# A change to a kernel

A Trainium2 kernel in raw Bass. Each change is traced through the code before it is run; then its result is given, and at the end why.

## The inputs

From the reference program:

~~~python
kernel_name = 'mk_recurrent_d1_jaxref_r8_241f96'
_drawn_inputs = setup_inputs
def setup_inputs(seed: int=0):
    np.random.seed(seed)
    _w = jnp.asarray
    def _L0_attn_setup():
        import jax, jax.numpy as jnp
        import numpy as np
        H = 512
        D = H // 4
        key = jax.random.key(seed)
        k1, k2, k3, k4, k5 = jax.random.split(key, 5)
        x = jax.random.normal(k1, (4, 512, H), dtype=jnp.float32)
        s_in = 1.0 / np.sqrt(H)
        Wqkv = jax.random.normal(k2, (H, 3 * D), dtype=jnp.float32) * s_in
        bqkv = jax.random.normal(k3, (3 * D,), dtype=jnp.float32) * 0.01
        Wo = jax.random.normal(k4, (D, H), dtype=jnp.float32) * (1.0 / np.sqrt(D))
        bo = jax.random.normal(k5, (H,), dtype=jnp.float32) * 0.01
        return {'x': x, 'Wqkv': Wqkv, 'bqkv': bqkv, 'Wo': Wo, 'bo': bo}
    _L0_attn_in = _L0_attn_setup()
    def _L0_ffn_setup():
        import jax, jax.numpy as jnp
        import numpy as np
        H = 512
        I = 1792
        G = 128
        def dequant(q, s, g=G):
            O, In = q.shape
            return (q.reshape(O, In // g, g).astype(s.dtype) * s[:, :, None]).reshape(O, In)
        key = jax.random.key(seed)
        ks = jax.random.split(key, 7)
        x = jax.random.normal(ks[0], (2, 256, H), dtype=jnp.float32)
        def mk_qlinear(kq, ksc, out_d, in_d):
            q = jax.random.randint(kq, (out_d, in_d), -8, 8, dtype=jnp.int32)
            s = jax.random.uniform(ksc, (out_d, in_d // G), dtype=jnp.float32, minval=0.005, maxval=0.02)
            return (q, s)
        gate_q, gate_s = mk_qlinear(ks[1], ks[2], I, H)
        up_q, up_s = mk_qlinear(ks[3], ks[4], I, H)
        down_q, down_s = mk_qlinear(ks[5], ks[6], H, I)
        return {'x': x, 'gate_q': gate_q, 'gate_s': gate_s, 'up_q': up_q, 'up_s': up_s, 'down_q': down_q, 'down_s': down_s}
    _L0_ffn_in = _L0_ffn_setup()
    _d = {'L0_attn_x': _L0_attn_in['x'], 'L0_attn_Wqkv': _L0_attn_in['Wqkv'], 'L0_attn_bqkv': _L0_attn_in['bqkv'], 'L0_attn_Wo': _L0_attn_in['Wo'], 'L0_attn_bo': _L0_attn_in['bo'], 'L0_ffn_gate_q': _L0_ffn_in['gate_q'], 'L0_ffn_gate_s': _L0_ffn_in['gate_s'], 'L0_ffn_up_q': _L0_ffn_in['up_q'], 'L0_ffn_up_s': _L0_ffn_in['up_s'], 'L0_ffn_down_q': _L0_ffn_in['down_q'], 'L0_ffn_down_s': _L0_ffn_in['down_s']}
    _x0 = _d['L0_attn_x']
    _d['L0_attn_x'] = jax.random.normal(jax.random.fold_in(jax.random.key(seed), 1), (1, 2048, 512), dtype=_x0.dtype)
    del _x0
    return _d
def setup_inputs(seed=0):
    import zlib
    import numpy as np
    out = dict(_drawn_inputs(seed))
    spreads = {}
    factors = {'L0_attn_bo': 2.688}
    for name, (base, spread) in spreads.items():
        noise = np.random.default_rng([zlib.crc32(name.encode()), seed]).standard_normal(out[name].shape)
        drawn = base * np.exp(spread * noise) if base else spread * noise
        out[name] = jnp.asarray(drawn.astype(out[name].dtype))
    for name, factor in factors.items():
        out[name] = (out[name] * factor).astype(out[name].dtype)
    return out
~~~

## The kernel

This version passes the check below. Parts that the changes do not touch are left out, as marked.

~~~python
from contextlib import ExitStack
import concourse.bass as bass
from concourse import mybir
F32 = mybir.dt.float32
F16 = mybir.dt.float16
BF16 = mybir.dt.bfloat16
I32 = mybir.dt.int32
ALU = mybir.AluOpType
ACT = mybir.ActivationFunctionType
AX_X = mybir.AxisListType.X
AX_XY = mybir.AxisListType.XY
ABSMAX = bass.bass_isa.ReduceOp.absmax
P = 128
ROWS = 2048
HID = 512
D = HID // 4
INNER = 1792
LN_EPS = 1e-5
HT = HID // P
OT = INNER // P
RT = ROWS // P
CHUNK = 512
NC = ROWS // CHUNK
TPC = CHUNK // P
HALF = 1024
NH = ROWS // HALF
X_EXP = 11
X_SCALE = float(2 ** X_EXP)
PROB_EXP = 8
SHIFT_EXP = 22
# ... lines 31 to 33 left out
SCALE_BITS = float((127 + 14 + 127) << 23)
INVERSE_BITS = float((127 + 127) << 23)
FULL = [("g", 0), ("u", 0), ("y", 0), ("g", 1), ("u", 1), ("y", 1),
        ("g", 2), ("u", 2), ("y", 2), ("g", 3), ("u", 3), ("y", 3)]
OPEN = [x for x in FULL if x[0] != "y"]
ACT_DRAINS = [("g", 0), ("u", 0), ("y", 1), ("y", 2), ("y", 3)]
DVE_DRAINS = [x for x in FULL if x not in ACT_DRAINS]
RING = 4
STEPS = NH * OT
MAX_ITEMS = [2, 2, 2, 1, 1, 1, 1, 2, 2, 2, 0, 0, 0, 0, 0, 0]
SHIFT_AT = 10
INVERT_AT = 4
OUT_AT = 12
LAG = 3
def before(step, of, opening):
    if isinstance(step, int) and step <= 2:
        return opening * step
    return (step - 2) * of + 2 * opening
def slot_of(step, at):
    if isinstance(step, int) and step < 2:
        return (step * len(OPEN) + at + 2) % (RING - 1)
    return at % RING
def products_before(step):
    return before(step, len(FULL), len(OPEN))
def act_drains_before(step):
    return before(step, len(ACT_DRAINS), 2)
def dve_drains_before(step):
    return before(step, len(DVE_DRAINS), 6)
def build(nc, x, xT, wqkv, bqkv, wo, bo, gate_q, gate_s, up_q, up_s, down_q, down_s, outT):
    ctx = ExitStack()
    with ctx:
        def sb(name, shape, dt, scope=ctx):
            return scope.enter_context(nc.sbuf_tensor(name, shape, dt))
        def pb(name, shape, dt, scope=ctx):
            return scope.enter_context(nc.psum_tensor(name, shape, dt))
        def sem(name):
            return ctx.enter_context(nc.semaphore(name))
# ... lines 71 to 92 left out
        fit = sb("fit", [P, 4], F32)
# ... lines 94 to 98 left out
        x_rows = sb("x_rows", [P, RT, HID], F32, rows_scope)
# ... lines 100 to 108 left out
        wo16 = sb("wo16", [P, 2, HID], F16, late)
# ... lines 110 to 123 left out
        xn16 = sb("xn16", [P, 2 * TPC, 2, HID], F16, early)
        kept = ExitStack()
        sb("over_wo16_max", [P, 1024 + 64], F16, kept)
        wqkv16 = sb("wqkv16", [P, 2, HT, 3 * D], F16, kept)
        wqkv32 = sb("wqkv32", [P, HT, 3 * D], F32, kept)
        wo32 = sb("wo32", [P, HID], F32, kept)
        qkv32 = sb("qkv32", [P, 3, CHUNK], F32, kept)
        bn6 = sb("bn6", [P, RT, 6], F32, kept)
        mean_var = sb("mean_var", [P, RT, 2], F32, kept)
# ... lines 133 to 138 left out
        x_mul = sb("x_mul", [P, RT], F32, kept)
        x_add = sb("x_add", [P, RT], F32, kept)
# ... lines 141 to 160 left out
        tail_ps = pb("tail_ps", [P, CHUNK], F32, attps)
        attps.close()
        ffn_ps = pb("ffn_ps", [P, RING, 2, CHUNK], F32)
        names = """x_landed weights_landed wo_landed scales_landed residual_landed int4_landed
            out_stored identity_zeroed identity_ready consts_ready absmax_ready absmax_spread
            scales_ready scaled_w w16_hi w16_ready wo16_hi
            var_ready std_ready moments_done moments_ready xn32_ready xn_hi_ready xn_lo_ready
            xn_transposed xn_stored q_product k_product v_product qkv32_ready qkv_hi_ready
            qkv_lo_ready max_product max_reduced max_done max_moved shift_ready score_product
            exp32_done exp16_done p_lo_ready pv_product p_summed sum_hi_ready sum_split sum_spread
            sum_inverted o_copied o_scaled o32_ready o_hi_ready o_lo_ready attn_product attn_stored
            dve_small ysum_zeroed ffn_product act_drained dve_drained silu_done h_ready h_hi_ready
            h_lo_ready y_added final_silu final_scaled final_ready""".split()
        s = {n: sem(n) for n in names}
        def first(n):
            return isinstance(n, int) and n == 0
        block = ctx.enter_context(nc.Block())
        @block.sync
        def _(sp):
            xv = x.rearrange("(t p) h -> p t h", p=P)
            for c in range(NC):
                if c:
                    sp.wait_ge(s["x_landed"], 16 * c)
                sp.dma_start(x_rows[:, c * TPC:(c + 1) * TPC, :],
                             xv[:, c * TPC:(c + 1) * TPC, :]).then_inc(s["x_landed"], 16)
            xTv = xT.rearrange("(j p) r -> p j r", p=P)
            outv = outT.rearrange("(j p) r -> p j r", p=P)
            sp.wait_ge(s["attn_stored"], NC * HT)
            for half in range(NH):
                rows = slice(half * HALF, (half + 1) * HALF)
                if half:
                    sp.wait_ge(s["out_stored"], 16 * half * HT)
                sp.dma_start(x_res[:], xTv[:, :, rows]).then_inc(s["residual_landed"], 16)
                for j in range(HT):
                    sp.wait_ge(s["final_ready"], half * HT + j + 1)
                    sp.dma_start(outv[:, j, rows], x_res[:, j, :]).then_inc(s["out_stored"], 16)
            sp.wait_ge(s["out_stored"], 16 * NH * HT)
        @block.gpsimd
        def _(pool):
# ... lines 200 to 209 left out
            for t in range(RT):
                if t % TPC == 0:
                    pool.wait_ge(s["moments_ready"], t // TPC + 1)
                if t >= 2 * TPC:
                    pool.wait_ge(s["xn_transposed"], t - 2 * TPC + 1)
                nc.gpsimd.tensor_scalar(xn16[:, t % (2 * TPC), 0, :], x_rows[:, t, :],
                                        x_mul[:, t:t + 1], x_add[:, t:t + 1],
                                        ALU.mult, ALU.add).then_inc(s["xn_hi_ready"], 1)
                pool.wait_ge(s["xn_hi_ready"], t + 1)
                nc.gpsimd.tensor_scalar(x_rows[:, t, :], x_rows[:, t, :],
                                        x_mul[:, t:t + 1], x_add[:, t:t + 1],
                                        ALU.mult, ALU.add).then_inc(s["xn32_ready"], 1)
            for dst, src in ((gate16, gate_q), (up16, up_q), (down16, down_q)):
                pool.dma_start(dst[:], src).then_inc(s["int4_landed"], 16)
            pool.wait_ge(s["xn_lo_ready"], RT)
            nc.gpsimd.memset(ysum[:], 0.0).then_inc(s["ysum_zeroed"], 1)
            def sum_probabilities(n):
# ... lines 227 to 238 left out
            with pool.Fori(1, NC) as n:
                sum_probabilities(n)
            def add(t, j, rows, drained):
                pool.wait_ge(s["act_drained"], drained)
                if not (isinstance(t, int) and t == 2):
                    pool.wait_ge(s["y_added"], (t - 3) * 3 + j)
                nc.gpsimd.tensor_tensor(ysum[:, j, rows], ysum[:, j, rows], y_part[:, j - 1, :],
                                        ALU.add).then_inc(s["y_added"], 1)
# ... lines 247 to 257 left out
            def final_add(half, j):
                rows = slice(half * HALF, (half + 1) * HALF)
                pool.wait_ge(s["final_scaled"], half * HT + j + 1)
                pool.wait_ge(s["residual_landed"], 16 * (half + 1))
                xr = x_res[:, j, :] if isinstance(j, int) else \
                    x_res[:, bass.ds(j, 1), :].rearrange("p a r -> p (a r)")
                ys = ysum[:, j, rows] if isinstance(j, int) else \
                    ysum[:, bass.ds(j, 1), rows].rearrange("p a r -> p (a r)")
                nc.gpsimd.tensor_tensor(xr, ys, xr, ALU.add).then_inc(s["final_ready"], 1)
# ... lines 267 to 287 left out
        def _(act):
            act.dma_start(wqkv32[:], wqkv.rearrange("(i p) f -> p i f", p=P)
                          ).then_inc(s["weights_landed"], 16)
            act.dma_start(bqkv_col[:], bqkv).then_inc(s["scales_landed"], 16)
            act.dma_start(gate_col[:], gate_s).then_inc(s["scales_landed"], 16)
            act.dma_start(up_col[:], up_s).then_inc(s["scales_landed"], 16)
            act.dma_start(wo32[:], wo).then_inc(s["wo_landed"], 16)
            act.dma_start(bo_col[:], bo).then_inc(s["scales_landed"], 16)
            act.dma_start(down_col[:], down_s).then_inc(s["scales_landed"], 16)
            def square_root(batch, tiles):
                act.wait_ge(s["var_ready"], batch + 1)
                nc.scalar.activation(std[:, tiles], var_eps[:, tiles], ACT.Sqrt
                                     ).then_inc(s["std_ready"], 1)
            def store_transposed(c, tiles):
                for t in tiles:
                    act.wait_ge(s["xn_transposed"], c * TPC + t + 1)
                    nc.scalar.activation(xnT[:, :, :, bass.ds(c * CHUNK + t * P, P)],
                                         xn_ps[:, t % 2, :, :, :], ACT.Copy
                                         ).then_inc(s["xn_stored"], 1)
            def store_qk(c):
                for i, (product, dst) in enumerate((("q_product", q16), ("k_product", k16))):
                    act.wait_ge(s[product], c + 1)
                    if not first(c):
                        act.wait_ge(s["qkv_lo_ready"], c * 3 - 2 + i)
                    args = dict(scale=qkv_unscale[:, 0:1], bias=bqkv_sc[:, i:i + 1])
                    nc.scalar.activation(dst[:, 0, bass.ds(c * CHUNK, CHUNK)], qkv_ps[:, i, :],
                                         ACT.Identity, **args).then_inc(s["qkv_hi_ready"], 1)
                    nc.scalar.activation(qkv32[:, i, :], qkv_ps[:, i, :], ACT.Identity, **args
                                         ).then_inc(s["qkv32_ready"], 1)
            def store_v(c):
                act.wait_ge(s["v_product"], c + 1)
                if not first(c):
                    act.wait_ge(s["qkv_lo_ready"], c * 3)
                nc.scalar.activation(v16[:, 0, bass.ds(c * TPC, TPC), :],
                                     qkv_ps[:, 2, :].rearrange("p (t d) -> p t d", d=D), ACT.Copy,
                                     scale=qkv_unscale[:, 0:1]).then_inc(s["qkv_hi_ready"], 1)
                nc.scalar.activation(qkv32[:, 2, :], qkv_ps[:, 2, :], ACT.Copy,
                                     scale=qkv_unscale[:, 0:1]).then_inc(s["qkv32_ready"], 1)
            square_root(0, slice(0, TPC))
            act.wait_ge(s["scaled_w"], 1)
            nc.scalar.activation(wqkv16[:, 0, :, :], wqkv32[:], ACT.Copy).then_inc(s["w16_hi"], 1)
            act.wait_ge(s["scaled_w"], 2)
            nc.scalar.activation(wo16[:, 0, :], wo32[:], ACT.Copy).then_inc(s["wo16_hi"], 1)
            square_root(1, slice(TPC, RT))
            store_transposed(0, range(TPC))
            def store_chunk(c):
                store_qk(c)
                store_transposed(c + 1, (0, 1))
                store_v(c)
                store_transposed(c + 1, (2, 3))
            store_chunk(0)
            with act.Fori(1, NC - 1) as c:
                store_chunk(c)
            store_qk(NC - 1)
            store_v(NC - 1)
            def exponentials(n, k):
                act.wait_ge(s["score_product"], n * RT + k + 1)
                if not first(n) or k >= 4:
                    act.wait_ge(s["p_lo_ready"], n * RT + k - 3)
                    if k >= 4:
                        act.wait_ge(s["p_summed"], n * (RT - 1) + max(k - 4, 1))
                    else:
                        act.wait_ge(s["p_summed"], n * (RT - 1) + k - 3)
                    act.wait_ge(s["pv_product"], n * RT + k - 3)
                nc.scalar.activation(p32[:, k % 4, :], score_ps[:, k % 4, :], ACT.Exp,
                                     scale=exp_scale[:, 0:1]).then_inc(s["exp32_done"], 1)
                nc.scalar.activation(p16[:, k % 4, 0, :], score_ps[:, k % 4, :], ACT.Exp,
                                     scale=exp_scale[:, 0:1]).then_inc(s["exp16_done"], 1)
            def copy_o(m):
                act.wait_ge(s["pv_product"], (m + 1) * RT)
                if not first(m):
                    act.wait_ge(s["o_scaled"], m)
                nc.scalar.activation(o_raw[:], o_ps[:], ACT.Copy).then_inc(s["o_copied"], 1)
            def add_v_bias(m):
                act.wait_ge(s["o_scaled"], m + 1)
                if not first(m):
                    act.wait_ge(s["o_lo_ready"], m)
                    act.wait_ge(s["attn_product"], m * HT)
                args = dict(bias=bqkv_sc[:, 2:3])
                nc.scalar.activation(o32[:], o_norm[:], ACT.Identity, **args).then_inc(s["o32_ready"], 1)
                nc.scalar.activation(o16[:, 0, :], o_norm[:], ACT.Identity, **args
                                     ).then_inc(s["o_hi_ready"], 1)
            def store_attention(m, j):
                act.wait_ge(s["attn_product"], m * HT + j + 1)
                nc.scalar.activation(attnT[:, j, bass.ds(m * CHUNK, CHUNK)], tail_ps[:], ACT.Identity,
                                     scale=attn_unscale[:, 0:1], bias=bo_col[:, j:j + 1]
                                     ).then_inc(s["attn_stored"], 1)
# ... lines 375 to 388 left out
            def drain(t, order, item, dst, scale):
                act.wait_ge(s["ffn_product"], products_before(t) + order.index(item) + 1)
                src = ffn_ps[:, slot_of(t, order.index(item)), :, :]
                nc.scalar.activation(dst.rearrange("p (a b) -> p a b", b=CHUNK), src, ACT.Copy,
                                     scale=scale).then_inc(s["act_drained"], 1)
            def start_sums(t, order, parity, tile):
                if not (isinstance(t, int) and t < 2):
                    act.wait_ge(s["h_ready"], t - 1)
                drain(t, order, ("g", 0), g32[:, parity, :], gate_dq[:, bass.ds(tile, 1), 0])
                drain(t, order, ("u", 0), u32[:, parity, :], up_dq[:, bass.ds(tile, 1), 0])
            def silu_of(t, parity):
                act.wait_ge(s["dve_drained"], dve_drains_before(t + 1) - 1)
                if not first(t):
                    act.wait_ge(s["h_ready"], t)
                nc.scalar.activation(silu32[:], g32[:, parity, :], ACT.Silu).then_inc(s["silu_done"], 1)
            def h_hi(t, parity):
                act.wait_ge(s["h_ready"], t + 1)
                if not (isinstance(t, int) and t < 2):
                    act.wait_ge(s["ffn_product"], products_before(t + 1))
                nc.scalar.activation(h16[:, parity, 0, :], h32[:, parity, :], ACT.Copy
                                     ).then_inc(s["h_hi_ready"], 1)
            def y_drain(t, order, tile, j):
                if not (isinstance(t, int) and t == 2):
                    act.wait_ge(s["y_added"], (t - 3) * 3 + j)
                drain(t, order, ("y", j), y_part[:, j - 1, :], down_dq[:, j, bass.ds(tile, 1)])
            def ffn_step(t, parity, tile, y_tile):
                start_sums(t, FULL, parity, tile)
                y_drain(t, FULL, y_tile, 1)
                h_hi(t - 1, 1 - parity)
                y_drain(t, FULL, y_tile, 2)
                silu_of(t, parity)
                y_drain(t, FULL, y_tile, 3)
            def final_silu(half, j):
                rows = slice(half * HALF, (half + 1) * HALF)
                nc.scalar.activation(ysum[:, bass.ds(j, 1), rows], ysum[:, bass.ds(j, 1), rows],
                                     ACT.Silu).then_inc(s["final_silu"], 1)
# ... lines 425 to 463 left out
        def _(dve):
            small = [0]
            def chain(op):
                small[0] += 1
                op.then_inc(s["dve_small"], 1)
                dve.wait_ge(s["dve_small"], small[0])
            def moments(batch, chunks):
                tiles = slice(chunks[0] * TPC, (chunks[-1] + 1) * TPC)
                for c in chunks:
                    dve.wait_ge(s["x_landed"], c * 16 + 16)
                    for t in range(c * TPC, (c + 1) * TPC):
                        last = nc.vector.bn_stats(bn6[:, t, :], x_rows[:, t, :])
                chain(last)
                for t in range(tiles.start, tiles.stop):
                    last = nc.vector.bn_aggr(mean_var[:, t, :], bn6[:, t, :])
                chain(last)
                nc.vector.tensor_scalar(var_eps[:, tiles], mean_var[:, tiles, 1], LN_EPS, None, ALU.add
                                        ).then_inc(s["var_ready"], 1)
                dve.wait_ge(s["std_ready"], batch + 1)
                chain(nc.vector.reciprocal(rstd0[:, tiles], std[:, tiles]))
                chain(nc.vector.tensor_tensor(newton[:, tiles], var_eps[:, tiles], rstd0[:, tiles],
                                              ALU.mult))
                chain(nc.vector.tensor_tensor(newton2[:, tiles], newton[:, tiles], rstd0[:, tiles],
                                              ALU.mult))
                chain(nc.vector.tensor_scalar(newton3[:, tiles], newton2[:, tiles], -0.5 * X_SCALE,
                                              1.5 * X_SCALE, ALU.mult, ALU.add))
                chain(nc.vector.tensor_tensor(x_mul[:, tiles], newton3[:, tiles], rstd0[:, tiles],
                                              ALU.mult))
                nc.vector.scalar_tensor_tensor(x_add[:, tiles], mean_var[:, tiles, 0], -1.0,
                                               x_mul[:, tiles], ALU.mult, ALU.mult
                                               ).then_inc(s["moments_ready"], len(chunks))
            def split_xn(c):
                for t in range(TPC):
                    dve.wait_ge(s["xn32_ready"], c * TPC + t + 1)
                    nc.vector.tensor_tensor(xn16[:, (c * TPC + t) % (2 * TPC), 1, :],
                                            x_rows[:, c * TPC + t, :],
                                            xn16[:, (c * TPC + t) % (2 * TPC), 0, :],
                                            ALU.subtract).then_inc(s["xn_lo_ready"], 1)
            def split_qk(c):
                for i, dst in enumerate((q16, k16)):
                    dve.wait_ge(s["qkv32_ready"], c * 3 + i + 1)
                    nc.vector.tensor_tensor(dst[:, 1, bass.ds(c * CHUNK, CHUNK)], qkv32[:, i, :],
                                            dst[:, 0, bass.ds(c * CHUNK, CHUNK)],
                                            ALU.subtract).then_inc(s["qkv_lo_ready"], 1)
            def split_v(c):
                dve.wait_ge(s["qkv32_ready"], c * 3 + 3)
                nc.vector.tensor_tensor(v16[:, 1, bass.ds(c * TPC, TPC), :],
                                        qkv32[:, 2, :].rearrange("p (t d) -> p t d", d=D),
                                        v16[:, 0, bass.ds(c * TPC, TPC), :],
                                        ALU.subtract).then_inc(s["qkv_lo_ready"], 1)
            def reduce_scores(n, item):
                dve.wait_ge(s["max_product"], n * RT + item + 1)
                nc.vector.reduce_max(max_parts[:, item % 4, item // 4:item // 4 + 1],
                                     max_ps[:, item % 2, :], AX_X).then_inc(s["max_reduced"], 1)
            dve.wait_ge(s["weights_landed"], 16)
            nc.vector.reduce_max(absmax[:, 0:1], wqkv32[:], AX_XY, apply_absolute_value=True)
            dve.wait_ge(s["wo_landed"], 16)
            nc.vector.reduce_max(absmax[:, 1:2], wo32[:], AX_X, apply_absolute_value=True)
            dve.wait_ge(s["scales_landed"], 5 * 16)
            nc.vector.reduce_max(absmax[:, 2:3], bqkv_col[:], AX_X, apply_absolute_value=True)
            nc.vector.reduce_max(absmax[:, 3:4], gate_col[:], AX_XY, apply_absolute_value=True)
            nc.vector.reduce_max(absmax[:, 4:5], up_col[:], AX_XY, apply_absolute_value=True
                                 ).then_inc(s["absmax_ready"], 1)
            moments(0, [0])
            dve.wait_ge(s["absmax_spread"], 1)
            nc.vector.tensor_scalar(bound[:, 0:2], absmax_all[:, 0:2], 2.0 ** -20, None, ALU.max)
            chain(nc.vector.scalar_tensor_tensor(bound[:, 2:3], absmax_all[:, 0:1], QKV_L1,
# ... lines 531 to 533 left out
            chain(nc.vector.tensor_scalar(bound[:, 2:4], bound[:, 2:4], 2.0 ** -20, None, ALU.max))
            chain(nc.vector.tensor_scalar(fit[:].bitcast(I32), bound[:].bitcast(I32), 0x7F800000, None,
                                          ALU.bitwise_and))
            chain(nc.vector.tensor_scalar(fit[:].bitcast(I32), fit[:].bitcast(I32), -1.0, SCALE_BITS,
                                          ALU.mult, ALU.add))
            nc.vector.tensor_scalar(wqkv32[:], wqkv32[:], fit[:, 0:1], None, ALU.mult
                                    ).then_inc(s["scaled_w"], 1)
            nc.vector.tensor_scalar(wo32[:], wo32[:], fit[:, 1:2], None, ALU.mult
                                    ).then_inc(s["scaled_w"], 1)
            chain(nc.vector.tensor_scalar(unfit[:].bitcast(I32), fit[:].bitcast(I32), -1.0,
                                          INVERSE_BITS, ALU.mult, ALU.add))
            nc.vector.tensor_scalar(qkv_unscale[:], unfit[:, 0:1], fit[:, 2:3], 1.0 / X_SCALE,
# ... lines 546 to 553 left out
            nc.vector.tensor_scalar(up_dq[:], up_col[:], fit[:, 3:4], 1.0 / X_SCALE, ALU.mult, ALU.mult)
            nc.vector.tensor_scalar(down_dq[:], down_col[:], unfit[:, 3:4], None, ALU.mult
                                    ).then_inc(s["scales_ready"], 1)
            dve.wait_ge(s["w16_hi"], 1)
            nc.vector.tensor_tensor(wqkv16[:, 1, :, :], wqkv32[:], wqkv16[:, 0, :, :], ALU.subtract
                                    ).then_inc(s["w16_ready"], 1)
            split_xn(0)
            dve.wait_ge(s["wo16_hi"], 1)
            nc.vector.tensor_tensor(wo16[:, 1, :], wo32[:], wo16[:, 0, :], ALU.subtract
                                    ).then_inc(s["w16_ready"], 1)
            moments(1, list(range(1, NC)))
            for c in range(NC):
                if c + 1 < NC:
                    split_xn(c + 1)
                split_qk(c)
                for j in range(TPC):
                    reduce_scores(0, c * TPC + j)
                split_v(c)
            def shift_of(n):
                dve.wait_ge(s["max_reduced"], (n + 1) * RT)
                nc.vector.reduce_max(max_col[:], max_parts[:], AX_X).then_inc(s["max_done"], 1)
                dve.wait_ge(s["max_done"], n + 1)
                nc.vector.tensor_scalar(max_less[:], max_col[:], shift_less[:, 0:1],
                                        -(2.0 ** -SHIFT_EXP), ALU.subtract, ALU.mult
                                        ).then_inc(s["max_moved"], 1)
                dve.wait_ge(s["max_moved"], n + 1)
                for j in range(TPC):
                    block_of = neg_max[:, bass.ds(n, 1), j * P:(j + 1) * P].rearrange("p a q -> p (a q)")
                    last = nc.vector.tensor_scalar(block_of, ident[:], max_less[:, j:j + 1], None,
                                                   ALU.mult)
                last.then_inc(s["shift_ready"], 1)
            def p_lo(n, k):
                dve.wait_ge(s["exp16_done"], n * RT + k + 1)
                nc.vector.tensor_tensor(p16[:, k % 4, 1, :], p32[:, k % 4, :], p16[:, k % 4, 0, :],
                                        ALU.subtract).then_inc(s["p_lo_ready"], 1)
            def split_sum(m):
                dve.wait_ge(s["p_summed"], (m + 1) * (RT - 1))
                if not first(m):
                    dve.wait_ge(s["sum_spread"], m)
                nc.vector.tensor_copy(p_sum16[:, 0, :], p_sum[:]).then_inc(s["sum_hi_ready"], 1)
                dve.wait_ge(s["sum_hi_ready"], m + 1)
                nc.vector.tensor_tensor(p_sum16[:, 1, :], p_sum[:], p_sum16[:, 0, :], ALU.subtract
                                        ).then_inc(s["sum_split"], 1)
            def invert_sum(m, j):
                dve.wait_ge(s["sum_spread"], m + 1)
                part = slice(j * P, (j + 1) * P)
                nc.vector.reciprocal(inv_sum[:, part], tail_ps[:, part]).then_inc(s["sum_inverted"], 1)
            def scale_o(m):
                dve.wait_ge(s["o_copied"], m + 1)
                dve.wait_ge(s["sum_inverted"], (m + 1) * TPC)
                if not first(m):
                    dve.wait_ge(s["o_hi_ready"], m)
                nc.vector.tensor_tensor(o_norm[:], o_raw[:], inv_sum[:], ALU.mult
                                        ).then_inc(s["o_scaled"], 1)
            def split_o(m):
                dve.wait_ge(s["o_hi_ready"], m + 1)
                nc.vector.tensor_tensor(o16[:, 1, :], o32[:], o16[:, 0, :], ALU.subtract
                                        ).then_inc(s["o_lo_ready"], 1)
# ... lines 612 to 635 left out
            def accumulate(t, order, item, dst, scale):
                dve.wait_ge(s["ffn_product"], products_before(t) + order.index(item) + 1)
                dst = dst.rearrange("p (a b) -> p a b", b=CHUNK)
                nc.vector.scalar_tensor_tensor(dst, ffn_ps[:, slot_of(t, order.index(item)), :, :], scale,
                                               dst, ALU.mult, ALU.add).then_inc(s["dve_drained"], 1)
            def make_h(t, parity):
                dve.wait_ge(s["silu_done"], t + 1)
                dve.wait_ge(s["dve_drained"], dve_drains_before(t + 1))
                if not (isinstance(t, int) and t < 2):
                    dve.wait_ge(s["h_lo_ready"], t - 1)
                nc.vector.tensor_tensor(h32[:, parity, :], silu32[:], u32[:, parity, :], ALU.mult
                                        ).then_inc(s["h_ready"], 1)
# ... lines 648 to 668 left out
            def final_scale(half, j):
                rows = slice(half * HALF, (half + 1) * HALF)
                dve.wait_ge(s["final_silu"], half * HT + j + 1)
                ys = ysum[:, bass.ds(j, 1), rows]
                nc.vector.tensor_tensor(ys, ys, attnT[:, bass.ds(j, 1), rows], ALU.mult
                                        ).then_inc(s["final_scaled"], 1)
# ... lines 675 to 701 left out
            def close(product, j, tile, sums):
                dve.wait_ge(s["ffn_product"], products_before(STEPS) + product + 1)
                dve.wait_ge(s[sums[0]], sums[1])
                dst = ysum[:, j, rows].rearrange("p (a b) -> p a b", b=CHUNK)
                nc.vector.scalar_tensor_tensor(dst, ffn_ps[:, j, :, :], down_dq[:, j, tile:tile + 1],
                                               dst, ALU.mult, ALU.add).then_inc(s["dve_drained"], 1)
# ... lines 708 to 726 left out
        def _(pe):
            PAIRS = ((0, 0), (0, 1), (1, 0))
            def transpose_xn(c, t):
                if not (isinstance(c, int) and c * TPC + t < 2):
                    pe.wait_ge(s["xn_stored"], c * TPC + t - 1)
                pe.wait_ge(s["xn_lo_ready"], c * TPC + t + 1)
                for part in range(2):
                    for i in range(HT):
                        last = nc.tensor.transpose(
                            xn_ps[:, t % 2, part, i, :],
                            xn16[:, (c * TPC + t) % (2 * TPC), part, i * P:(i + 1) * P], ident[:])
                last.then_inc(s["xn_transposed"], 1)
            def project_qk(c):
                pe.wait_ge(s["xn_stored"], (c + 1) * TPC)
                for n, name in ((0, "q_product"), (1, "k_product")):
                    if not first(c):
                        pe.wait_ge(s["qkv32_ready"], c * 3 - 2 + n)
                    for i in range(HT):
                        for w, a in PAIRS:
                            last = nc.tensor.matmul(qkv_ps[:, n, :],
                                                    wqkv16[:, w, i, n * D:(n + 1) * D],
                                                    xnT[:, a, i, bass.ds(c * CHUNK, CHUNK)],
                                                    start=(i == 0 and (w, a) == (0, 0)),
                                                    stop=(i == HT - 1 and (w, a) == (1, 0)))
                    last.then_inc(s[name], 1)
            def project_v(c):
                if not first(c):
                    pe.wait_ge(s["qkv32_ready"], c * 3)
                for t in range(TPC):
                    for i in range(HT):
                        for a, w in PAIRS:
                            last = nc.tensor.matmul(qkv_ps[:, 2, t * D:(t + 1) * D],
                                                    xnT[:, a, i, bass.ds(c * CHUNK + t * P, P)],
                                                    wqkv16[:, w, i, 2 * D:3 * D],
                                                    start=(i == 0 and (a, w) == (0, 0)),
                                                    stop=(i == HT - 1 and (a, w) == (1, 0)))
                last.then_inc(s["v_product"], 1)
            def max_scores(n, item):
                if not (isinstance(n, int) and n == 0 and item < 2):
                    pe.wait_ge(s["max_reduced"], n * RT + item - 1)
                q0, key0 = n * CHUNK + (item % 4) * P, (item // 4) * CHUNK
                nc.tensor.matmul(max_ps[:, item % 2, :], q16[:, 0, bass.ds(q0, P)],
                                 k16[:, 0, key0:key0 + CHUNK],
                                 start=True, stop=True).then_inc(s["max_product"], 1)
            pe.wait_ge(s["identity_ready"], 1)
            for t in range(TPC):
                transpose_xn(0, t)
            pe.wait_ge(s["w16_ready"], 1)
            for c in range(NC):
                if c == 0:
                    pe.wait_ge(s["scales_ready"], 1)
                project_qk(c)
                if c + 1 < NC:
                    transpose_xn(c + 1, 0)
                    transpose_xn(c + 1, 1)
                project_v(c)
                pe.wait_ge(s["qkv_hi_ready"], c * 3 + 2)
                for t in range(TPC):
                    max_scores(0, c * TPC + t)
                    if c + 1 < NC and t >= 2:
                        transpose_xn(c + 1, t)
            pe.wait_ge(s["consts_ready"], 1)
            pe.wait_ge(s["qkv_lo_ready"], 3 * NC)
            pe.wait_ge(s["w16_ready"], 2)
            def scores(n, k):
                if not first(n) or k >= 4:
# ... lines 793 to 801 left out
            def weighted_values(n, k):
                pe.wait_ge(s["p_lo_ready"], n * RT + k + 1)
                if k == 0 and not first(n):
                    pe.wait_ge(s["o_copied"], n)
                for i, (a, b) in enumerate(PAIRS):
                    last = nc.tensor.matmul(o_ps[:], v16[:, a, k, :], p16[:, k % 4, b, :],
                                            start=(k == 0 and i == 0), stop=(k == RT - 1 and i == 2))
                last.then_inc(s["pv_product"], 1)
            def spread_sum(m):
                pe.wait_ge(s["sum_split"], m + 1)
                if not first(m):
                    pe.wait_ge(s["attn_stored"], m * HT)
                for part in range(2):
                    last = nc.tensor.matmul(tail_ps[:], ones16[:], p_sum16[:, part, :],
                                            start=(part == 0), stop=(part == 1))
                last.then_inc(s["sum_spread"], 1)
            def attention_out(m, j):
                if j == 0:
                    pe.wait_ge(s["o_lo_ready"], m + 1)
                else:
                    pe.wait_ge(s["attn_stored"], m * HT + j)
                for i, (a, b) in enumerate(PAIRS):
                    last = nc.tensor.matmul(tail_ps[:], wo16[:, a, j * P:(j + 1) * P], o16[:, b, :],
                                            start=(i == 0), stop=(i == 2))
                last.then_inc(s["attn_product"], 1)
# ... lines 827 to 849 left out
            def drained(t, order, at):
                item = order[at]
                if item in ACT_DRAINS:
                    own = [x for x in ACT_DRAINS if x in order].index(item)
                    pe.wait_ge(s["act_drained"], act_drains_before(t) + own + 1)
                else:
                    own = [x for x in order if x in DVE_DRAINS].index(item)
                    pe.wait_ge(s["dve_drained"], dve_drains_before(t) + own + 1)
# ... lines 858 to 868 left out
            def down_product(slot, j, tile, h_parity):
                for half in range(2):
                    for part in range(2):
                        last = nc.tensor.matmul(
                            ffn_ps[:, slot, half, :],
                            down16[:, bass.ds(tile, 1), j * P:(j + 1) * P].rearrange("p a b -> p (a b)"),
                            h16[:, h_parity, part, half * CHUNK:(half + 1) * CHUNK],
                            start=(part == 0), stop=(part == 1))
                last.then_inc(s["ffn_product"], 1)
            def opening_step(t, at):
                n = t * len(OPEN) + at - (RING - 1)
                if n >= 0:
                    drained(n // len(OPEN), OPEN, n % len(OPEN))
                gate_up_product(t, OPEN, at, t, 0)
# ... lines 883 to 938 left out
def kernel(L0_attn_x, L0_attn_Wqkv, L0_attn_bqkv, L0_attn_Wo, L0_attn_bo, L0_ffn_gate_q,
# ... lines 940 to 943 left out
    def columns(a, width):
        a = np.asarray(a).reshape(-1, P, width)
        return a.transpose(1, 0, 2)
    def grouped(q):
        q = np.asarray(q)
        return q.T.reshape(-1, P, q.shape[0]).transpose(1, 0, 2)
# ... lines 950 to 960 left out
    args = [nc.dram_tensor(name, a.shape, mybir.dt.from_np(a.dtype), kind="ExternalInput").ap()
            for name, a in arrays.items()]
    out = nc.dram_tensor("outT", (HID, ROWS), F32, kind="ExternalOutput").ap()
# ... lines 964 to 967 left out
~~~

## The check

Each version is built for the chip and then run in the instruction-level simulator with its race detector on. The run must end, and the outputs must be finite and agree with the reference within bounds. A version can fail by a data race, a semaphore race, a deadlock, NaN or inf, wrong values, a read of memory that it has not written, or a refusal by the build. The simulator fills memory that was never written with NaN and refuses most reads of bytes that still belong to an earlier tile. The race detector takes semaphore waits and drains, with what follows from them, as order. Queue order serves between TensorE's matmuls and transposes, except in the row-tile case below; on another engine it does not order a compute instruction's write after an earlier compute instruction's read, whatever the distance. It also counts as data races, when nothing orders them, two engines on one PSUM bank and 32-partition quadrant, reads included; two matmuls from different row tiles of one tiling mode into one bank and quadrant; and two Pool instructions in which different Q7 cores both read or both write the same 16 partitions, the cores being counted from each operand's start partition. A wait on an engine's compute instruction covers its earlier compute instructions. Most reads of SBUF or PSUM bytes last written under another tensor's name are refused, padding included.

## Change 1, to the kernel above

~~~diff
--- before.py
+++ after.py
@@ -161,9 +161,9 @@
         tail_ps = pb("tail_ps", [P, CHUNK], F32, attps)
         attps.close()
         ffn_ps = pb("ffn_ps", [P, RING, 2, CHUNK], F32)
-        names = """x_landed weights_landed wo_landed scales_landed residual_landed int4_landed
+        names = """weights_landed wo_landed scales_landed residual_landed int4_landed
             out_stored identity_zeroed identity_ready consts_ready absmax_ready absmax_spread
-            scales_ready scaled_w w16_hi w16_ready wo16_hi
+            scales_ready fit_ready xn32_second w16_hi w16_ready wo16_hi
             var_ready std_ready moments_done moments_ready xn32_ready xn_hi_ready xn_lo_ready
             xn_transposed xn_stored q_product k_product v_product qkv32_ready qkv_hi_ready
             qkv_lo_ready max_product max_reduced max_done max_moved shift_ready score_product
@@ -172,6 +172,7 @@
             dve_small ysum_zeroed ffn_product act_drained dve_drained silu_done h_ready h_hi_ready
             h_lo_ready y_added final_silu final_scaled final_ready""".split()
         s = {n: sem(n) for n in names}
+        x_landed = [sem(f"x_landed_{c}") for c in range(NC)]
         def first(n):
             return isinstance(n, int) and n == 0
         block = ctx.enter_context(nc.Block())
@@ -179,10 +180,8 @@
         def _(sp):
             xv = x.rearrange("(t p) h -> p t h", p=P)
             for c in range(NC):
-                if c:
-                    sp.wait_ge(s["x_landed"], 16 * c)
                 sp.dma_start(x_rows[:, c * TPC:(c + 1) * TPC, :],
-                             xv[:, c * TPC:(c + 1) * TPC, :]).then_inc(s["x_landed"], 16)
+                             xv[:, c * TPC:(c + 1) * TPC, :]).then_inc(x_landed[c], 16)
             xTv = xT.rearrange("(j p) r -> p j r", p=P)
             outv = outT.rearrange("(j p) r -> p j r", p=P)
             sp.wait_ge(s["attn_stored"], NC * HT)
@@ -215,6 +214,8 @@
                 nc.gpsimd.tensor_scalar(xn16[:, t % (2 * TPC), 0, :], x_rows[:, t, :],
                                         x_mul[:, t:t + 1], x_add[:, t:t + 1],
                                         ALU.mult, ALU.add).then_inc(s["xn_hi_ready"], 1)
+                if t < 2 * TPC:
+                    continue
                 pool.wait_ge(s["xn_hi_ready"], t + 1)
                 nc.gpsimd.tensor_scalar(x_rows[:, t, :], x_rows[:, t, :],
                                         x_mul[:, t:t + 1], x_add[:, t:t + 1],
@@ -294,10 +295,16 @@
             act.dma_start(wo32[:], wo).then_inc(s["wo_landed"], 16)
             act.dma_start(bo_col[:], bo).then_inc(s["scales_landed"], 16)
             act.dma_start(down_col[:], down_s).then_inc(s["scales_landed"], 16)
-            def square_root(batch, tiles):
-                act.wait_ge(s["var_ready"], batch + 1)
+            def square_root(c):
+                tiles = slice(c * TPC, (c + 1) * TPC)
+                act.wait_ge(s["var_ready"], c + 1)
                 nc.scalar.activation(std[:, tiles], var_eps[:, tiles], ACT.Sqrt
                                      ).then_inc(s["std_ready"], 1)
+            def normalise(t):
+                act.wait_ge(s["xn_hi_ready"], t + 1)
+                nc.scalar.activation(x_rows[:, t, :], x_rows[:, t, :], ACT.Identity,
+                                     scale=x_mul[:, t:t + 1], bias=x_add[:, t:t + 1]
+                                     ).then_inc(s["xn32_ready"], 1)
             def store_transposed(c, tiles):
                 for t in tiles:
                     act.wait_ge(s["xn_transposed"], c * TPC + t + 1)
@@ -323,23 +330,27 @@
                                      scale=qkv_unscale[:, 0:1]).then_inc(s["qkv_hi_ready"], 1)
                 nc.scalar.activation(qkv32[:, 2, :], qkv_ps[:, 2, :], ACT.Copy,
                                      scale=qkv_unscale[:, 0:1]).then_inc(s["qkv32_ready"], 1)
-            square_root(0, slice(0, TPC))
-            act.wait_ge(s["scaled_w"], 1)
-            nc.scalar.activation(wqkv16[:, 0, :, :], wqkv32[:], ACT.Copy).then_inc(s["w16_hi"], 1)
-            act.wait_ge(s["scaled_w"], 2)
-            nc.scalar.activation(wo16[:, 0, :], wo32[:], ACT.Copy).then_inc(s["wo16_hi"], 1)
-            square_root(1, slice(TPC, RT))
+            square_root(0)
+            normalise(0)
+            normalise(1)
+            act.wait_ge(s["fit_ready"], 1)
+            nc.scalar.activation(wqkv16[:, 0, :, :], wqkv32[:], ACT.Copy, scale=fit[:, 0:1]
+                                 ).then_inc(s["w16_hi"], 1)
+            normalise(2)
+            normalise(3)
+            nc.scalar.activation(wo16[:, 0, :], wo32[:], ACT.Copy, scale=fit[:, 1:2]
+                                 ).then_inc(s["wo16_hi"], 1)
             store_transposed(0, range(TPC))
-            def store_chunk(c):
+            square_root(1)
+            for c in range(NC):
                 store_qk(c)
-                store_transposed(c + 1, (0, 1))
+                if c + 1 < NC:
+                    store_transposed(c + 1, (0, 1))
                 store_v(c)
-                store_transposed(c + 1, (2, 3))
-            store_chunk(0)
-            with act.Fori(1, NC - 1) as c:
-                store_chunk(c)
-            store_qk(NC - 1)
-            store_v(NC - 1)
+                if c + 1 < NC:
+                    store_transposed(c + 1, (2, 3))
+                if c + 2 < NC:
+                    square_root(c + 2)
             def exponentials(n, k):
                 act.wait_ge(s["score_product"], n * RT + k + 1)
                 if not first(n) or k >= 4:
@@ -467,19 +478,20 @@
                 small[0] += 1
                 op.then_inc(s["dve_small"], 1)
                 dve.wait_ge(s["dve_small"], small[0])
-            def moments(batch, chunks):
-                tiles = slice(chunks[0] * TPC, (chunks[-1] + 1) * TPC)
-                for c in chunks:
-                    dve.wait_ge(s["x_landed"], c * 16 + 16)
-                    for t in range(c * TPC, (c + 1) * TPC):
-                        last = nc.vector.bn_stats(bn6[:, t, :], x_rows[:, t, :])
+            def variances(c):
+                tiles = slice(c * TPC, (c + 1) * TPC)
+                dve.wait_ge(x_landed[c], 16)
+                for t in range(tiles.start, tiles.stop):
+                    last = nc.vector.bn_stats(bn6[:, t, :], x_rows[:, t, :])
                 chain(last)
                 for t in range(tiles.start, tiles.stop):
                     last = nc.vector.bn_aggr(mean_var[:, t, :], bn6[:, t, :])
                 chain(last)
                 nc.vector.tensor_scalar(var_eps[:, tiles], mean_var[:, tiles, 1], LN_EPS, None, ALU.add
                                         ).then_inc(s["var_ready"], 1)
-                dve.wait_ge(s["std_ready"], batch + 1)
+            def factors(c):
+                tiles = slice(c * TPC, (c + 1) * TPC)
+                dve.wait_ge(s["std_ready"], c + 1)
                 chain(nc.vector.reciprocal(rstd0[:, tiles], std[:, tiles]))
                 chain(nc.vector.tensor_tensor(newton[:, tiles], var_eps[:, tiles], rstd0[:, tiles],
                                               ALU.mult))
@@ -489,12 +501,23 @@
                                               1.5 * X_SCALE, ALU.mult, ALU.add))
                 chain(nc.vector.tensor_tensor(x_mul[:, tiles], newton3[:, tiles], rstd0[:, tiles],
                                               ALU.mult))
-                nc.vector.scalar_tensor_tensor(x_add[:, tiles], mean_var[:, tiles, 0], -1.0,
-                                               x_mul[:, tiles], ALU.mult, ALU.mult
-                                               ).then_inc(s["moments_ready"], len(chunks))
+                op = nc.vector.scalar_tensor_tensor(x_add[:, tiles], mean_var[:, tiles, 0], -1.0,
+                                                    x_mul[:, tiles], ALU.mult, ALU.mult)
+                op.then_inc(s["moments_ready"], 1)
+            def normalise_second():
+                dve.wait_ge(s["moments_ready"], 2)
+                for t in range(TPC, 2 * TPC):
+                    dve.wait_ge(s["xn_hi_ready"], t + 1)
+                    nc.vector.tensor_scalar(x_rows[:, t, :], x_rows[:, t, :], x_mul[:, t:t + 1],
+                                            x_add[:, t:t + 1], ALU.mult, ALU.add
+                                            ).then_inc(s["xn32_second"], 1)
             def split_xn(c):
                 for t in range(TPC):
-                    dve.wait_ge(s["xn32_ready"], c * TPC + t + 1)
+                    if c == 1:
+                        dve.wait_ge(s["xn32_second"], t + 1)
+                    else:
+                        dve.wait_ge(s["xn32_ready"], max(c - 1, 0) * TPC + t + 1)
+                        dve.wait_ge(s["xn_hi_ready"], c * TPC + t + 1)
                     nc.vector.tensor_tensor(xn16[:, (c * TPC + t) % (2 * TPC), 1, :],
                                             x_rows[:, c * TPC + t, :],
                                             xn16[:, (c * TPC + t) % (2 * TPC), 0, :],
@@ -515,6 +538,7 @@
                 dve.wait_ge(s["max_product"], n * RT + item + 1)
                 nc.vector.reduce_max(max_parts[:, item % 4, item // 4:item // 4 + 1],
                                      max_ps[:, item % 2, :], AX_X).then_inc(s["max_reduced"], 1)
+            variances(0)
             dve.wait_ge(s["weights_landed"], 16)
             nc.vector.reduce_max(absmax[:, 0:1], wqkv32[:], AX_XY, apply_absolute_value=True)
             dve.wait_ge(s["wo_landed"], 16)
@@ -524,7 +548,7 @@
             nc.vector.reduce_max(absmax[:, 3:4], gate_col[:], AX_XY, apply_absolute_value=True)
             nc.vector.reduce_max(absmax[:, 4:5], up_col[:], AX_XY, apply_absolute_value=True
                                  ).then_inc(s["absmax_ready"], 1)
-            moments(0, [0])
+            factors(0)
             dve.wait_ge(s["absmax_spread"], 1)
             nc.vector.tensor_scalar(bound[:, 0:2], absmax_all[:, 0:2], 2.0 ** -20, None, ALU.max)
             chain(nc.vector.scalar_tensor_tensor(bound[:, 2:3], absmax_all[:, 0:1], QKV_L1,
@@ -534,12 +558,9 @@
             chain(nc.vector.tensor_scalar(bound[:, 2:4], bound[:, 2:4], 2.0 ** -20, None, ALU.max))
             chain(nc.vector.tensor_scalar(fit[:].bitcast(I32), bound[:].bitcast(I32), 0x7F800000, None,
                                           ALU.bitwise_and))
-            chain(nc.vector.tensor_scalar(fit[:].bitcast(I32), fit[:].bitcast(I32), -1.0, SCALE_BITS,
-                                          ALU.mult, ALU.add))
-            nc.vector.tensor_scalar(wqkv32[:], wqkv32[:], fit[:, 0:1], None, ALU.mult
-                                    ).then_inc(s["scaled_w"], 1)
-            nc.vector.tensor_scalar(wo32[:], wo32[:], fit[:, 1:2], None, ALU.mult
-                                    ).then_inc(s["scaled_w"], 1)
+            nc.vector.tensor_scalar(fit[:].bitcast(I32), fit[:].bitcast(I32), -1.0, SCALE_BITS,
+                                    ALU.mult, ALU.add).then_inc(s["fit_ready"], 1)
+            dve.wait_ge(s["fit_ready"], 1)
             chain(nc.vector.tensor_scalar(unfit[:].bitcast(I32), fit[:].bitcast(I32), -1.0,
                                           INVERSE_BITS, ALU.mult, ALU.add))
             nc.vector.tensor_scalar(qkv_unscale[:], unfit[:, 0:1], fit[:, 2:3], 1.0 / X_SCALE,
@@ -554,21 +575,30 @@
             nc.vector.tensor_scalar(up_dq[:], up_col[:], fit[:, 3:4], 1.0 / X_SCALE, ALU.mult, ALU.mult)
             nc.vector.tensor_scalar(down_dq[:], down_col[:], unfit[:, 3:4], None, ALU.mult
                                     ).then_inc(s["scales_ready"], 1)
+            split_xn(0)
             dve.wait_ge(s["w16_hi"], 1)
-            nc.vector.tensor_tensor(wqkv16[:, 1, :, :], wqkv32[:], wqkv16[:, 0, :, :], ALU.subtract
-                                    ).then_inc(s["w16_ready"], 1)
-            split_xn(0)
+            nc.vector.scalar_tensor_tensor(wqkv16[:, 1, :, :], wqkv32[:], fit[:, 0:1],
+                                           wqkv16[:, 0, :, :], ALU.mult, ALU.subtract
+                                           ).then_inc(s["w16_ready"], 1)
+            variances(1)
             dve.wait_ge(s["wo16_hi"], 1)
-            nc.vector.tensor_tensor(wo16[:, 1, :], wo32[:], wo16[:, 0, :], ALU.subtract
-                                    ).then_inc(s["w16_ready"], 1)
-            moments(1, list(range(1, NC)))
+            nc.vector.scalar_tensor_tensor(wo16[:, 1, :], wo32[:], fit[:, 1:2], wo16[:, 0, :],
+                                           ALU.mult, ALU.subtract).then_inc(s["w16_ready"], 1)
+            factors(1)
+            normalise_second()
             for c in range(NC):
+                if c:
+                    for j in range(TPC):
+                        reduce_scores(0, (c - 1) * TPC + j)
                 if c + 1 < NC:
                     split_xn(c + 1)
+                if c + 2 < NC:
+                    variances(c + 2)
+                    factors(c + 2)
                 split_qk(c)
-                for j in range(TPC):
-                    reduce_scores(0, c * TPC + j)
                 split_v(c)
+            for j in range(TPC):
+                reduce_scores(0, (NC - 1) * TPC + j)
             def shift_of(n):
                 dve.wait_ge(s["max_reduced"], (n + 1) * RT)
                 nc.vector.reduce_max(max_col[:], max_parts[:], AX_X).then_inc(s["max_done"], 1)
@@ -776,15 +806,17 @@
                 if c == 0:
                     pe.wait_ge(s["scales_ready"], 1)
                 project_qk(c)
-                if c + 1 < NC:
-                    transpose_xn(c + 1, 0)
-                    transpose_xn(c + 1, 1)
-                project_v(c)
-                pe.wait_ge(s["qkv_hi_ready"], c * 3 + 2)
                 for t in range(TPC):
-                    max_scores(0, c * TPC + t)
-                    if c + 1 < NC and t >= 2:
+                    if t == 2:
+                        project_v(c)
+                    if c:
+                        pe.wait_ge(s["qkv_hi_ready"], c * 3)
+                        max_scores(0, (c - 1) * TPC + t)
+                    if c + 1 < NC:
                         transpose_xn(c + 1, t)
+            pe.wait_ge(s["qkv_hi_ready"], NC * 3)
+            for t in range(TPC):
+                max_scores(0, (NC - 1) * TPC + t)
             pe.wait_ge(s["consts_ready"], 1)
             pe.wait_ge(s["qkv_lo_ready"], 3 * NC)
             pe.wait_ge(s["w16_ready"], 2)
~~~

### Trace

1. The hunks in order.
 - Names: `x_landed` and `scaled_w` go; `fit_ready` and `xn32_second` come, plus four semaphores `x_landed[c]`.
 - SP: the four x loads are issued without waits, each on its own semaphore.
 - Pool: for t < 8 only the fp16 `xn16[:, t % 8, 0, :]` is written; the fp32 in-place pass stays for t = 8..15.
 - ACT: `square_root(c)` per chunk; `normalise(t)` writes `x_rows` tiles 0..3 in place; weights are scaled by `fit` while being copied to fp16; the `Fori` becomes a static loop with `square_root(c + 2)` at its end.
 - DVE: `moments` splits into `variances` and `factors`; `normalise_second` handles tiles 4..7; `split_xn` waits change; the low weight halves come from `scalar_tensor_tensor`; the chunk loop is reordered, with `reduce_scores` one chunk late and first.
 - PE: `max_scores` is one chunk late and interleaved with `transpose_xn(c + 1, t)`; `project_v` comes at t == 2.

2. x loads. Each `x_landed[c]` gets one increment of 16 and one wait, `dve.wait_ge(x_landed[c], 16)`. The Trainium skill says that two DMAs in flight on one semaphore can fill each other's count; separate semaphores avoid that. The destinations are disjoint tile ranges. Nothing printed still uses the old name.

3. `xn32_ready` now has two incrementing engines: ACT for tiles 0..3 (values 1..4) and Pool for tiles 8..15 (5..12). Could a Pool increment satisfy a wait meant for ACT? Pool at t = 8 first does `pool.wait_ge(s["moments_ready"], 3)`. The third increment is in `factors(2)`, which DVE issues after `split_xn(0)` has waited for `xn32_ready` 4. Pool's first increment is therefore after all four of ACT's. In `split_xn(2)` the value is `max(1, 0) * 4 + t + 1` = 5..8, and for c = 3 it is 9..12, which matches.

4. In-place `x_rows`. ACT `normalise(t)` waits `xn_hi_ready` t + 1, so Pool's read of the tile is finished; Pool waited on `moments_ready` 1, so the DVE statistics reads and the writes of `x_mul` and `x_add` are finished too. For tiles 4..7, `normalise_second` waits `moments_ready` 2 and `xn_hi_ready` 5..8, and the earlier `bn_stats` on its own engine is covered by `chain(last)`. `split_xn(1)` waits `xn32_second` t + 1. These accesses are ordered.

5. Weights. `fit` is finished by an op that increments `fit_ready`, and both DVE and ACT wait for 1. ACT computes fp16(w * fit); DVE computes `wqkv32 * fit - hi` with operators `ALU.mult, ALU.subtract`, the intended remainder. The scales are [P, 1] fp32 in SBUF, legal on both engines. Loading of `wo32` is covered through DVE's wait on `wo_landed` before `fit_ready`. The pre-loop Pool lines that raise `absmax_spread` and `identity_ready` are left out; no printed new wait precedes them on Pool.

6. Start-up, for a cycle. DVE: `variances(0)`, the absmax ops, `factors(0)` (needs ACT `square_root(0)`, ACT's first compute), then `moments_ready` is 1. Pool writes hi tiles 0..3 and ACT normalises 0 and 1. `fit_ready` comes from DVE, ACT writes the weights and normalises 2 and 3, and DVE runs `split_xn(0)`: `xn_lo_ready` is 4. PE transposes tiles 0..3 and ACT stores them, `xn_stored` 4. ACT `square_root(1)` gives `std_ready` 2, DVE `factors(1)` gives `moments_ready` 2, Pool hi tiles 4..7, then `normalise_second`. All of it advances.

7. Chunk c = 0. DVE skips the reductions (`if c:`), and `split_xn(1)` takes `xn_lo_ready` to 8. `variances(2)` runs and `factors(2)` waits `std_ready` 3.
 PE: `project_qk(0)`, `transpose_xn(1, 0)` needs `xn_lo_ready` 5 and `xn_stored` 3; `transpose_xn(1, 1)` needs 6 and 4; then `project_v(0)`; then tiles 6 and 7 need lo 7 and 8 and stored 5 and 6.
 ACT stores q, k, transposes 4 and 5, v, transposes 6 and 7, then reaches `square_root(2)`, with `var_ready` 3 present. DVE gets `std_ready` 3 and then runs `split_qk(0)` and `split_v(0)` against `qkv32_ready` 1..3. This trip ends with `xn_lo_ready` = 8, `xn_stored` = 8, `max_product` = 0.

8. Chunk c = 1, the two engines side by side.
 PE: `project_qk(1)` needs `xn_stored` 8 and `qkv32_ready` 1 and 2; present. At t = 0, `qkv_hi_ready` 3 is present, and `max_scores(0, 0)` raises `max_product` to 1. Next, since `c + 1 < NC`, `transpose_xn(2, 0)` executes `pe.wait_ge(s["xn_lo_ready"], c * TPC + t + 1)` with c = 2, t = 0, that is 9. Only after that does t = 1 issue `max_scores(0, 1)`.
 DVE: the trip begins with `for j in range(TPC): reduce_scores(0, (c - 1) * TPC + j)`. For j = 0 it needs `max_product` 1 and proceeds. For j = 1 it needs `max_product` 2. Only after j = 3 does it reach `split_xn(c + 1)` = `split_xn(2)`.

9. Can anything break that circle? `xn_lo_ready` is raised, in the printed code, only inside `split_xn`, and `split_xn(0)` and `split_xn(1)` give exactly 8. `max_product` is raised only by `max_scores`, so it stays at 1 until PE passes its wait for 9. PE waits for DVE's ninth low split; DVE waits for PE's second score product. Both waits stand in their engine's instruction stream ahead of the instruction the other needs.
 Does the PE reorder window help? The Trainium skill says that only LDWEIGHTS is pulled ahead and that matmuls stay in program order; a later `max_scores` cannot overtake the transpose. The former order differed: DVE ran `split_xn(c + 1)` before the chunk's `reduce_scores`, so tile 8's low half did not depend on the scores.

10. Is `split_xn(2)` merely late on its inputs, making this a matter of timing? Pool can produce tile 8 (`moments_ready` 3 and `xn_transposed` 1 are there) and raise `xn32_ready` to 5, but DVE never gets to consume it. The stall does not depend on timing.

11. Remaining places. PE's score products after the loop and DVE's closing `reduce_scores` for items 12..15 agree in count, but are never reached. ACT would stop in chunk 1 at `store_transposed(2, (0, 1))`, waiting for `xn_transposed` 9.

12. Weighing. The shared `xn32_ready` and the in-place tiles are ordered, and the arithmetic holds. The circular wait between `transpose_xn(2, 0)` at `xn_lo_ready` 9 and `reduce_scores(0, 1)` at `max_product` 2 occurs on every schedule, and no earlier race was found. The forecast is a deadlock in the second chunk of the projection loop.

Verdict before the run: it deadlocks (chance of passing: 3 in 100).

### Result

The version deadlocked.

~~~text
DeadlockException: Deadlock detected!
simulate(): machine quiescent with 28 timeline(s) still parked — deadlock:
  core 0 I-116: parked on SemWait { wait: SyncWait { sync_type: semaphore, id: 120, ant_name: Some("moments_ready"), wait_mode: sem_ge_imm, wait_value: Some(4), wait_reg: None }, receive_overhead_ns: 8 }
  core 0 I-1762: parked on SemWait { wait: SyncWait { sync_type: semaphore, id: 132, ant_name: Some("max_product"), wait_mode: sem_ge_imm, wait_value: Some(2), wait_reg: None }, receive_overhead_ns: 7 }
  core 0 I-3208: parked on SemWait { wait: SyncWait { sync_type: semaphore, id: 123, ant_name: Some("xn_lo_ready"), wait_mode: sem_ge_imm, wait_value: Some(9), wait_reg: None }, receive_overhead_ns: 29 }
[cut]
~~~

## Trying a fix

Steps 8 and 9 found it: `max_product` 2 is DVE's wait in `reduce_scores(0, 1)`, `xn_lo_ready` 9 is PE's in `transpose_xn(2, 0)`. `moments_ready` 4 is Pool's consequent wait for `factors(3)`. The reductions must follow `split_xn(c + 1)` but precede `factors(c + 2)`. The message is cut.

~~~diff
--- before.py
+++ after.py
@@ -588,9 +588,9 @@
             normalise_second()
             for c in range(NC):
+                if c + 1 < NC:
+                    split_xn(c + 1)
                 if c:
                     for j in range(TPC):
                         reduce_scores(0, (c - 1) * TPC + j)
-                if c + 1 < NC:
-                    split_xn(c + 1)
                 if c + 2 < NC:
                     variances(c + 2)
~~~

`split_xn(2)` needs only Pool tiles 8..11, so `xn_lo_ready` reaches 12 before any reduction. PE then alternates freely, and `max_scores(0, 2)` finds `max_reduced` 1. In chunk 1, `factors(3)` waits for `square_root(3)`, behind transposes that need those reductions, now already issued. Chunks 2 and 3 and the closing items agree in count. The remaining risk is a race, or an overlay in left-out lines, that the deadlock hid; it seems small. Chance of passing: 86 in 100.

The patched version passed the check.

The run confirms that the new DVE order ends the circle and that the later trips finish; no chip ran it. The patch cures the fault and keeps the late scores, but `reduce_scores` 0 now stands behind four low splits. "must follow `split_xn(c + 1)`" is too strong: reduction j needs only tile j − 1's split ahead of it. The demand that the reductions precede `factors(c + 2)` is too strong as well: only the trip's first two must, because the score products before the third and fourth transposes wait for them through `max_reduced`. No other printed place needs mending.

## Why change 1 failed

The rule comes from the code: a wait holds back what follows it on its engine.

In the first kernel `split_xn(2)` also stood behind `reduce_scores` 0 to 3 on DVE, but PE issued those four score products in the first trip, ahead of `transpose_xn(2, 0)`.

A chip would hang too: the Trainium skill's debugging page lists unsatisfiable semaphore waits as a cause of hangs. No chip run is shown.

The trace in hindsight. Steps 8 and 9 decided it. The 8 low splits, the single `max_product` increment and the wait for `xn_transposed` 9 in step 11 hold when recounted. One sentence of step 9 is false: in the former order tile 8's low half did stand behind the reductions of items 0 to 3, which DVE ran in the first trip. The forecast does not rest on that sentence.

Step 5 noted that the lines raising `absmax_spread` and `identity_ready` are left out; the run reached the second chunk, so those waits were met. Pool's parked wait at t = 12 confirms that `factors(2)` had run, as step 7 says. Whether the later chunks and the shared `xn32_ready` stay clean is settled for the simulator only, by the patched version, which passed with those waits kept.

To carry over. When a change interleaves two kinds of work per tile on one engine, compare that order with the consuming engine's: a batch of waits placed ahead of the increments that the first engine needs between its items closes a circle. Run the first trip in which both kinds are active, with semaphore values.
